# A change to a kernel

A Trainium2 kernel in raw Bass. Each change is traced through the code before it is run; then its result is given, and at the end why.

## The inputs

From the reference program:

~~~python
kernel_name = 'mk_seq_postln_d4_jaxref_r8_6eb67b'
~~~

The reference program's inputs, by name, type and shape:

~~~text
L0_attn_x: float32 [16, 256, 128]
L0_attn_Wq: float32 [128, 128]
L0_attn_bq: float32 [128]
L0_attn_Wk: float32 [128, 128]
L0_attn_bk: float32 [128]
L0_attn_Wv: float32 [128, 128]
L0_attn_bv: float32 [128]
L0_attn_Wo: float32 [128, 128]
L0_attn_bo: float32 [128]
L0_ffn_router_w: float32 [128, 8]
L0_ffn_w1: float32 [8, 128, 512]
L0_ffn_b1: float32 [8, 512]
L0_ffn_w2: float32 [8, 512, 128]
L0_ffn_b2: float32 [8, 128]
L1_attn_W: float32 [384, 128]
L1_attn_b: float32 [384]
L1_ffn_W_r: float32 [128, 128]
L1_ffn_W_k: float32 [128, 128]
L1_ffn_W_v: float32 [128, 128]
L1_ffn_mu_r: float32 [128]
L1_ffn_mu_k: float32 [128]
L2_attn_Wq: float32 [128, 128]
L2_attn_Wk: float32 [128, 128]
L2_attn_Wv: float32 [128, 128]
L2_attn_Wo: float32 [128, 128]
L2_ffn_W_r: float32 [128, 128]
L2_ffn_W_k: float32 [128, 128]
L2_ffn_W_v: float32 [128, 128]
L2_ffn_mu_r: float32 [128]
L2_ffn_mu_k: float32 [128]
L3_attn_W_q: float32 [128, 64]
L3_attn_W_k: float32 [128, 64]
L3_attn_W_v: float32 [128, 64]
L3_attn_W_o: float32 [64, 128]
L3_ffn_gate_w: float32 [16, 128]
L3_ffn_w1: float32 [16, 128, 512]
L3_ffn_w2: float32 [16, 512, 128]
~~~

## The kernel

This version passes the check below. Parts that the changes do not touch are left out, as marked.

~~~python
from contextlib import ExitStack
import numpy as np
import concourse.bass as bass
from concourse import mybir
P = 128
D = 128
SEQS = 16
S = 256
TILES = SEQS * S // P
HEADS = 16
DH = D // HEADS
SLOTS = 4
# ... lines 13 to 30 left out
        "r2", "m2", "w2"]
COLS = ["bq0", "bk0", "bq1", "bk1", "mr1", "mk1", "mr2", "mk2"]
ROWS = ["bv0", "bo0", "bv1"]
class Seq:
    def __init__(self, n, slot, least, turn):
        self.n, self.slot, self.least, self.turn = n, slot, least, turn
    def back(self, k):
        return self.n - (k if isinstance(self.n, int) else min(k, self.least))
def sweep(eng, lags, step, n=SEQS, lead=0):
    def peeled(s):
        step(lambda k: Seq(s - k, (s - k) % SLOTS, s - k, (s - k) // SLOTS) if 0 <= s - k < n else None)
    first = lags - 1 + lead
    full = n - first
    for s in range(first):
        peeled(s)
    with eng.Fori(0, full // SLOTS) as i:
        for c in range(SLOTS):
            s0 = first + c
            step(lambda k: Seq(SLOTS * i + (s0 - k), (s0 - k) % SLOTS, s0 - k,
# ... lines 50 to 55 stand in the diff
    eng.wait_ge(sem, n)
def wait_apart(eng, sem, n, passed):
    wait(eng, sem, n)
    eng.sem_inc(passed, 1)
def post_norm_stack(nc, x, mats, cols, rows, router0, pack0,
                    w_l3, wo_l3, gate, pack3, out):
    with ExitStack() as ctx:
        def sb(name, shape, dt=F32, at=ctx):
            return at.enter_context(nc.sbuf_tensor(name, shape, dt))
        def sem(name):
            return ctx.enter_context(nc.semaphore(name))
        xg = sb("xg", [P, TILES, D])
        wm = sb("wm", [P, len(MATS), D])
        cv = sb("cv", [P, len(COLS)])
        row1 = sb("row1", [1, len(ROWS) * D])
        rowb = sb("rowb", [P, len(ROWS), D])
        ident = sb("ident", [P, P])
        ident16 = sb("ident16", [P, P], BF16)
        ones = sb("ones", [P, P])
# ... lines 75 to 137 left out
        xt_sb = sem("xt_sb")
# ... lines 139 to 184 left out
        def load_x(sp, q, done, normed):
            sp.wait_ge(ln_x, 2 * normed) if normed else sp.wait_ge(x_in, 16)
            wait_apart(sp, xt_ps, done + q.back(3), passed)
            sp.dma_start(xs[q.slot][:, :, :], xg[:, bass.ds(2 * q.n, 2), :]).then_inc(x_loaded[q.slot], 16)
        def transpose_x(pe, q, done):
            pe.wait_ge(x_loaded[q.slot], 16 * (done // SLOTS + q.turn + 1))
            pe.transpose(p0[:, 0:P], xs[q.slot][:, 0, :], ident[:, :])
            pe.transpose(p0[:, P:S], xs[q.slot][:, 1, :], ident[:, :]).then_inc(xt_ps, 1)
        def copy_xt(act, q, done):
            act.wait_ge(xt_ps, done + q.n + 1)
            nc.scalar.copy(xt[q.slot][:, 1:1 + S], p0[:, 0:S]).then_inc(xt_sb, 1)
# ... lines 196 to 218 left out
        def heads_sync(sp, a, g, n):
            def step(at):
# ... lines 221 to 227 left out
                if (q := at(1)):
# ... lines 229 to 232 left out
                    wait_apart(sp, ts_ps, 16 * (a + q.back(3)), passed)
# ... lines 234 to 241 left out
            sweep(sp, 6, step)
        def heads_tensor(pe, a, g, causal, layer):
# ... lines 244 to 294 left out
            def between(at, j, u):
                if (j, u) == (0, 0) and (q := at(0)):
                    wait(pe, v_sb, 2 * (a + q.n))
                    wait(pe, ont_sb, a + q.back(3))
# ... lines 299 to 305 left out
                if j == 1 and (q := at(0)):
                    xq = xt[q.slot][:, 1:1 + S]
                    if u == 0:
                        pe.wait_ge(xt_sb, g + q.n + 1)
                        wait(pe, qk_sb, 2 * (a + q.n))
                        wait(pe, res_sb, n_of(layer) + q.back(3))
# ... lines 312 to 314 left out
                if (j, u) == (1, 1) and (q := at(2)):
                    if at(0):
                        pe.wait_ge(xt_sb, g + at(0).n + 1)
# ... lines 318 to 359 left out
            sweep(pe, 5, step)
        def n_of(layer):
            return 0 if layer == 0 else 4 * SEQS
        def heads_scalar(act, a, g, causal):
# ... lines 364 to 371 left out
            def step(at):
                for j in range(8):
# ... lines 374 to 382 left out
                    if j == 1 and (q := at(2)):
                        act.wait_ge(mt_ps, a + q.n + 1)
                        wait(act, ts_ps, 16 * (a + q.back(1)))
                        nc.scalar.copy(mt[q.slot % 2][:, :], p0[0:96, S:2 * S].bitcast(BF16)[:, 0:P]
                                       ).then_inc(mt_sb, 1)
                    if j == 2 and (q := at(0)):
                        act.wait_ge(qk_sb, 2 * (a + q.n + 1))
                        wait(act, to_scr, 16 * (a + q.back(1)))
# ... lines 391 to 394 left out
                    if j == 7 and (q := at(3)):
                        act.wait_ge(ont_ps, a + q.n + 1)
                        wait(act, y_ps, a + q.back(1))
                        nc.scalar.copy(ont[q.slot % 2][:, :], p0[:, 0:S]).then_inc(ont_sb, 1)
            sweep(act, 5, step)
        def heads_vector(dve, a, n, causal, layer):
            def row_max(q, j):
                b, qt = j // 2, j % 2
                if j == 0:
                    wait(dve, m_parts, 4 * (a + q.back(1)))
# ... lines 405 to 410 left out
            def split_max(q):
# ... lines 412 to 414 left out
                wait(dve, mt_ps, a + q.back(1))
# ... lines 416 to 425 left out
            def step(at):
                for j in range(8):
                    if (q := at(1) if j >= M0 else at(2)):
                        row_max(q, (j - M0) % 8)
                    if j == 0 and (q := at(4)):
                        dve.wait_ge(y_ps, a + q.n + 1)
                        wait(dve, ln_x, 2 * (n + q.back(3)))
# ... lines 433 to 444 left out
                    if j == 1 and (q := at(0)):
                        dve.wait_ge(qk_ps, a + q.n + 1)
                        wait(dve, part3, a + q.back(1))
# ... lines 448 to 488 left out
            sweep(dve, 5, step)
        def heads_pool(pool, a, n, layer):
            for i in range(SLOTS):
                nc.gpsimd.memset(qs[i][0:MAX_AT, :, :], 0.0).then_inc(qs_zero, 1)
            def step(at):
# ... lines 494 to 503 left out
                if layer == 0 and (q := at(3)):
                    pool.wait_ge(x_in, 16)
                    pool.wait_ge(rows_sb, len(ROWS))
                    wait(pool, res_sb, q.back(3))
                    for t in range(2):
                        ins = nc.gpsimd.tensor_tensor(xb[q.slot][:, t:t + 1, :], xg[:, bass.ds(2 * q.n + t, 1), :],
                                                      row("bo0").unsqueeze(1), ALU.add)
                    ins.then_inc(xb_sb, 1)
            sweep(pool, 5, step)
        pt0, pt1, pm0, pm1, po0, po1 = (b[:, i, :] for b in (pt, pm, po) for i in range(2))
        with ExitStack() as mem:
            kq = [sb(f"kq{i}", [P, 2, S], F32, mem) for i in range(2)]
            v1 = [sb(f"v1_{i}", [P, 2, D], F32, mem) for i in range(2)]
            vn = [sb(f"vn{i}", [P, 2, D], F32, mem) for i in range(2)]
            e1 = [sb(f"e1_{i}", [P, 2, S], F32, mem) for i in range(2)]
            m1 = [sb(f"m1_{i}", [P, 2], F32, mem) for i in range(2)]
            nb1 = [sb(f"nb1_{i}", [P, 2], F32, mem) for i in range(2)]
            sum1 = [sb(f"sum1_{i}", [P, 2], F32, mem) for i in range(2)]
            inv1 = [sb(f"inv1_{i}", [P, 2], F32, mem) for i in range(2)]
        kq_ps, kq_sb, v1_ps, v1_sb = sem("kq_ps"), sem("kq_sb"), sem("v1_ps"), sem("v1_sb")
        s1_ps, s1_max, s1_nb, e1_sb = sem("s1_ps"), sem("s1_max"), sem("s1_nb"), sem("e1_sb")
# ... lines 525 to 530 stand in the diff
                    wait(pe, e1_sb, 2 * q.n)
                    for t in range(2):
# ... lines 533 to 541 stand in the diff
                    wait(pe, res_sb, n + q.n)
                    for i in range(2):
                        for t in range(2):
                            last = pe.matmul(po0[:, i * P:i * P + P], e1[s][:, t, i * P:i * P + P],
                                             vn[s][:, t, :], start=(t == 0), stop=(t == 1))
                    last.then_inc(y1_ps, 1)
                if (q := at(0)):
                    pe.wait_ge(xt_sb, g + q.n + 1)
                    wait(pe, kq_sb, 2 * q.n)
                    xq = xt[q.slot][:, 1:1 + S]
                    pe.matmul(p1[:, 0:S], mat("q1"), xq, start=True, stop=True)
                    pe.matmul(p1[:, S:2 * S], mat("k1"), xq, start=True, stop=True).then_inc(kq_ps, 1)
                    wait(pe, v1_sb, q.n)
                    for t in range(2):
# ... lines 556 to 566 stand in the diff
                    wait(act, y1_ps, q.back(1))
                    for t in range(2):
# ... lines 569 to 577 stand in the diff
                    s = q.slot % 2
                    dve.wait_ge(s1_ps, q.n + 1)
                    nc.vector.tensor_reduce(m1[s][:, :], pt1[:, :].rearrange("p (t k) -> p t k", t=2), AX.X,
                                            ALU.max).then_inc(s1_max, 1)
                    dve.wait_ge(s1_max, q.n + 1)
                    nc.vector.tensor_scalar(nb1[s][:, :], m1[s][:, :], -1.0 / D, None,
                                            ALU.mult).then_inc(s1_nb, 1)
                if (q := at(0)):
                    s = q.slot % 2
                    dve.wait_ge(kq_ps, q.n + 1)
                    nc.vector.tensor_scalar(kq[s][:, 0, :], p1[:, 0:S], col("bq1"), None, ALU.add).then_inc(kq_sb, 1)
                    nc.vector.tensor_scalar(kq[s][:, 1, :], p1[:, S:2 * S], col("bk1"), None, ALU.add).then_inc(kq_sb, 1)
                    dve.wait_ge(v1_ps, q.n + 1)
                    wait(dve, vn_sb, 2 * (q.back(1)))
                    nc.vector.tensor_tensor(v1[s][:, :, :], pt0[:, 0:S].rearrange("p (t d) -> p t d", t=2),
                                            row("bv1").unsqueeze(1).to_broadcast([P, 2, D]), ALU.add).then_inc(v1_sb, 1)
                if (q := at(2)):
                    dve.wait_ge(y1_ps, q.n + 1)
                    add_x(dve, q, po0)
                    norm_stats(dve, q, n)
                if (q := at(1)):
                    s = q.slot % 2
                    dve.wait_ge(e1_sb, 2 * (q.n + 1))
                    nc.vector.reciprocal(inv1[s][:, :], sum1[s][:, :]).then_inc(inv1_sb, 1)
                    dve.wait_ge(inv1_sb, q.n + 1)
                    dve.wait_ge(v1_sb, q.n + 1)
# ... lines 604 to 610 stand in the diff
        with ExitStack() as mem:
            mix = [sb(f"mix{i}", [P, 2, S], F32, mem) for i in range(2)]
            before = [sb(f"before{i}", [P, 2, S], F32, mem) for i in range(2)]
            rs = [sb(f"rs{i}", [P, 2, D], F32, mem) for i in range(SLOTS)]
            kr = [sb(f"kr{i}", [P, S], F32, mem) for i in range(2)]
            ka = [sb(f"ka{i}", [P, S], F32, mem) for i in range(2)]
            gv = [sb(f"gv{i}", [P, 2, D], F32, mem) for i in range(2)]
        before_sb, mix_sb, r_ps, k_ps = sem("before_sb"), sem("mix_sb"), sem("r_ps"), sem("k_ps")
# ... lines 619 to 624 stand in the diff
                    wait(pe, r_sb, a + q.n)
                    for t in range(2):
                        last = pe.matmul(p1[:, t * P:t * P + P], mix[s][:, 0, t * P:t * P + P], mat(f"r{layer}"),
                                         start=True, stop=True)
# ... lines 629 to 637 stand in the diff
                    for t in range(2):
# ... lines 639 to 649 stand in the diff
                                         ACT.Sigmoid).then_inc(r_sb, 1)
# ... lines 651 to 659 stand in the diff
                    s = q.slot % 2
                    dve.wait_ge(xt_sb, g + q.n + 1)
                    wait(dve, k_ps, a + q.back(1))
                    for c in range(2):
                        nc.vector.tensor_scalar(before[s][:, c, :], xt[q.slot][:, 0:S],
                                                omu[:, 2 * layer - 2 + c:2 * layer - 1 + c], None,
                                                ALU.mult).then_inc(before_sb, 1)
                    for c, mu in ((0, "mr"), (1, "mk")):
                        dve.wait_ge(before_sb, 2 * (a + q.n) + 1 + c)
                        nc.vector.scalar_tensor_tensor(mix[s][:, c, :], xt[q.slot][:, 1:1 + S],
                                                       col(f"{mu}{layer}"), before[s][:, c, :],
                                                       ALU.mult, ALU.add).then_inc(mix_sb, 1)
                if (q := at(2)):
                    s = q.slot % 2
                    dve.wait_ge(vf_ps, a + q.n + 1)
                    nc.vector.tensor_tensor(gv[s][:, :, :], pt1[:, 0:S].rearrange("p (t d) -> p t d", t=2),
                                            rs[q.slot][:, :, :], ALU.mult).then_inc(gv_sb, 1)
                    dve.wait_ge(gv_sb, a + q.n + 1)
# ... lines 678 to 686 stand in the diff
                    wait(pool, vf_ps, a + q.back(1))
# ... lines 688 to 694 stand in the diff
                    norm_rstd(pool, q, n)
            sweep(pool, lags, step)
        with ExitStack() as mem:
            qt3 = [sb(f"qt3_{i}", [LD, S], F32, mem) for i in range(2)]
            vt3 = [sb(f"vt3_{i}", [LD, S], F32, mem) for i in range(2)]
            lowt = [sb(f"lowt{i}", [LD, S], F32, mem) for i in range(2)]
            low = [sb(f"low{i}", [P, S], F32, mem) for i in range(2)]
            elt = [sb(f"elt{i}", [LD, S], F32, mem) for i in range(2)]
            el = [sb(f"el{i}", [P, S], F32, mem) for i in range(2)]
            tok = [sb(f"tok{i}", [P, 2, 2, LD], F32, mem) for i in range(SLOTS)]
            am = [sb(f"am{i}", [P, 3, P], F32, mem) for i in range(2)]
            zq = [sb(f"zq{i}", [P, 2, LD], F32, mem) for i in range(2)]
            den = [sb(f"den{i}", [P, 2], F32, mem) for i in range(2)]
            den2 = [sb(f"den2_{i}", [P, 2], F32, mem) for i in range(2)]
            inv3 = [sb(f"inv3_{i}", [P, 2], F32, mem) for i in range(SLOTS)]
            o3 = [sb(f"o3_{i}", [P, 2, LD], F32, mem) for i in range(2)]
            ot3 = [sb(f"ot3_{i}", [P, P], F32, mem) for i in range(2)]
        t3_ps, tok_ps, low_sb, el_sb, qt3_sb, vt3_sb, tok_sb = (sem(s) for s in (
            "t3_ps", "tok_ps", "low_sb", "el_sb", "qt3_sb", "vt3_sb", "tok_sb"))
        a3_ps, z3_ps, am_sb, zq_sb, den_sb, den2_sb, inv3_sb = (sem(s) for s in (
            "a3_ps", "z3_ps", "am_sb", "zq_sb", "den_sb", "den2_sb", "inv3_sb"))
# ... lines 716 to 721 stand in the diff
                    wait(pe, o3_sb, q.n)
                    k0, k1 = tok[q.slot][:, 0, 1, :], tok[q.slot][:, 1, 1, :]
                    pe.matmul(po0[:, 0:LD], am[s][:, 0, :], k0, start=True, stop=True)
                    pe.matmul(po0[:, LD:2 * LD], am[s][:, 1, :], k0, start=True, stop=False)
                    pe.matmul(po0[:, LD:2 * LD], am[s][:, 2, :], k1, start=False, stop=True).then_inc(o3_ps, 1)
                if (q := at(1)):
                    s = q.slot % 2
                    pe.wait_ge(qt3_sb, q.n + 1)
                    pe.wait_ge(vt3_sb, q.n + 1)
                    wait(pe, am_sb, 2 * q.n)
                    pe.matmul(pt1[:, 0:S], vt3[s][:, 0:P], qt3[s][:, :], start=True, stop=True)
                    pe.matmul(pt1[:, S:S + P], vt3[s][:, P:S], qt3[s][:, P:S], start=True, stop=True).then_inc(a3_ps, 1)
                    pe.wait_ge(tok_sb, q.n + 1)
                    wait(pe, zq_sb, q.n)
                    k0, k1 = tok[q.slot][:, 0, 1, :], tok[q.slot][:, 1, 1, :]
# ... lines 737 to 746 stand in the diff
                    wait(pe, res_sb, n + q.n)
                    pe.transpose(po1[:, 0:P], o3[q.slot % 2][:, :, :].rearrange("p t d -> p (t d)"),
                                 ident[:, :]).then_inc(ot3_ps, 1)
                if (q := at(0)):
                    xq = xt[q.slot][:, 1:1 + S]
                    pe.wait_ge(xt_sb, g + q.n + 1)
                    wait(pe, qt3_sb, q.n)
                    pe.matmul(p1[0:LD, 0:S], wl[:, 0, :], xq, start=True, stop=True)
                    pe.matmul(p0[0:LD, S:2 * S], wl[:, 2, :], xq, start=True, stop=True).then_inc(t3_ps, 1)
                    wait(pe, tok_sb, q.n)
                    for t in range(2):
                        last = pe.matmul(pt0[:, t * P:t * P + P], xq[:, t * P:t * P + P],
                                         wl[:, 0:2, :].rearrange("p a b -> p (a b)"), start=True, stop=True)
                    last.then_inc(tok_ps, 1)
                if (q := at(2)):
                    pe.wait_ge(ot3_sb, q.n + 1)
                    wait(pe, res_sb, n + q.n)
                    for t in range(2):
                        last = pe.matmul((pm1, po1)[t][:, t * P:t * P + P], ot3[q.slot % 2][t * LD:t * LD + LD, :],
# ... lines 766 to 776 stand in the diff
                    nc.scalar.copy(ot3[q.slot % 2][:, :], po1[:, 0:P]).then_inc(ot3_sb, 1)
                if (q := at(0)):
                    s = q.slot % 2
                    act.wait_ge(t3_ps, q.n + 1)
                    wait(act, a3_ps, q.back(1))
                    nc.scalar.copy(vt3[s][:, :], p0[0:LD, S:2 * S]).then_inc(vt3_sb, 1)
                    act.wait_ge(low_sb, 2 * q.n + 1)
                    wait(act, tok_sb, q.back(1))
# ... lines 785 to 793 stand in the diff
                    s = q.slot % 2
                    dve.wait_ge(o3_ps, q.n + 1)
                    nc.vector.tensor_tensor(o3[s][:, :, :], po0[:, 0:2 * LD].rearrange("p (t d) -> p t d", t=2),
                                            inv3[q.slot][:, :].unsqueeze(2).to_broadcast([P, 2, LD]),
                                            ALU.mult).then_inc(o3_sb, 1)
                if (q := at(1)):
                    s = q.slot % 2
                    dve.wait_ge(a3_ps, q.n + 1)
                    nc.vector.tensor_tensor(am[s][:, 0:2, :], pt1[:, 0:S].rearrange("p (a b) -> p a b", a=2),
                                            upto[:, :, :], ALU.mult).then_inc(am_sb, 1)
                    nc.vector.tensor_tensor(am[s][:, 2, :], pt1[:, S:S + P], upto[:, 0, :], ALU.mult).then_inc(am_sb, 1)
                    dve.wait_ge(z3_ps, q.n + 1)
                    nc.vector.tensor_tensor(zq[s][:, :, :], pm0[:, 0:2 * LD].rearrange("p (t d) -> p t d", t=2),
                                            tok[q.slot][:, :, 0, :], ALU.mult).then_inc(zq_sb, 1)
                    dve.wait_ge(zq_sb, q.n + 1)
                    nc.vector.tensor_reduce(den[s][:, :], zq[s][:, :, :], AX.X, ALU.add).then_inc(den_sb, 1)
                    dve.wait_ge(den_sb, q.n + 1)
                    nc.vector.tensor_scalar(den2[s][:, :], den[s][:, :], 1e-6, None, ALU.max).then_inc(den2_sb, 1)
                    dve.wait_ge(den2_sb, q.n + 1)
                    nc.vector.reciprocal(inv3[q.slot][:, :], den2[s][:, :]).then_inc(inv3_sb, 1)
                    dve.wait_ge(inv3_sb, q.n + 1)
                if (q := at(0)):
                    s = q.slot % 2
                    dve.wait_ge(t3_ps, q.n + 1)
                    wait(dve, el_sb, 2 * (q.back(1)))
                    nc.vector.tensor_scalar(lowt[s][:, :], p1[0:LD, 0:S], 0.0, None, ALU.min).then_inc(low_sb, 1)
                    dve.wait_ge(tok_ps, q.n + 1)
                    nc.vector.tensor_scalar(low[s][:, :], pt0[:, 0:S], 0.0, None, ALU.min).then_inc(low_sb, 1)
                    dve.wait_ge(el_sb, 2 * q.n + 1)
                    nc.vector.scalar_tensor_tensor(qt3[s][:, :], p1[0:LD, 0:S], 0.0, elt[s][:, :], ALU.max,
                                                   ALU.add).then_inc(qt3_sb, 1)
                    dve.wait_ge(el_sb, 2 * q.n + 2)
                    nc.vector.scalar_tensor_tensor(tok[q.slot][:, :, :, :].rearrange("p a b c -> p (a b c)"),
                                                   pt0[:, 0:S], 0.0, el[s][:, :], ALU.max, ALU.add).then_inc(tok_sb, 1)
                if (q := at(2)):
                    dve.wait_ge(y3_ps, q.n + 1)
                    for t, bank in ((0, pm1), (1, po1)):
                        last = nc.vector.tensor_tensor(res[q.slot][:, t:t + 1, :],
                                                       bank[:, t * P:t * P + P].unsqueeze(1),
# ... lines 833 to 839 stand in the diff
                    wait_apart(sp, scattered[q.slot], before // SLOTS + each * q.turn, passed)
                    load_x(sp, q, g, n)
            sweep(sp, 3, step)
        def load_x_only(sp, lags, g, n):
            def step(at):
                if (q := at(0)):
                    load_x(sp, q, g, n)
            sweep(sp, lags, step)
        lg = [sb(f"lg{i}", [P, 2, EM]) for i in range(2)]
        top = [sb(f"top{i}", [P, 2, 8]) for i in range(2)]
        topi = [sb(f"topi{i}", [P, 2, 8], U32) for i in range(2)]
        topf = [sb(f"topf{i}", [P, 2, 8]) for i in range(2)]
        oh = [sb(f"oh{i}", [P, 2, 2, EM]) for i in range(2)]
        sel = [sb(f"sel{i}", [P, 2, EM], BF16) for i in range(SLOTS)]
        seen = [sb(f"seen{i}", [P, EM], BF16) for i in range(SLOTS)]
        rank = [sb(f"rank{i}", [P, 2, EM]) for i in range(2)]
        pick = [sb(f"pick{i}", [P, 2, 2, EM]) for i in range(2)]
        pl = [sb(f"pl{i}", [P, 4, 2]) for i in range(2)]
        gap = [sb(f"gap{i}", [P, 2, EM]) for i in range(2)]
        eg = [sb(f"eg{i}", [P, 2, EM]) for i in range(2)]
        place = [sb(f"place{i}", [P, 2, 2], U32) for i in range(SLOTS)]
        places = sb("places", [P, TILES, 2], U32)
        weight = sb("weight", [P, TILES, 2])
        xs0 = nc.dram_tensor("sorted0", (E0 * ROOM0 + 8 * S, D), F32).ap()
        ys0 = nc.dram_tensor("result0", (NG * S, D), F32).ap()
        xs3 = nc.dram_tensor("sorted3", (E3 * CAP3 + SEQS * S, D), F32).ap()
        ys3 = nc.dram_tensor("result3", (E3 * CAP3, D), F32).ap()
        DUMP = E3 * CAP3
        lg_ps, lg_sb, seen_sb, top_sb, topi_sb, topf_sb = (sem(s) for s in (
            "lg_ps", "lg_sb", "seen_sb", "top_sb", "topi_sb", "topf_sb"))
        oh_sb, sel_sb, rank_ps, rank_sb, pick_sb, pl_sb = (sem(s) for s in (
            "oh_sb", "sel_sb", "rank_ps", "rank_sb", "pick_sb", "pl_sb"))
        gap_sb, eg_sb, wt_sb, place_sb, zeroed = (sem(s) for s in (
            "gap_sb", "eg_sb", "wt_sb", "place_sb", "zeroed"))
        scattered = [sem(f"scattered{i}") for i in range(SLOTS)]
        def route_tensor(pe, a, g, E, rw):
            def step(at):
# ... lines 877 to 882 stand in the diff
                    wait(pe, rank_sb, a + q.n)
                    s = sel[q.slot]
                    pe.matmul(pt0[:, 0:E], upto16[:, :], s[:, 0, 0:E], start=True, stop=False)
                    pe.matmul(pt0[:, 0:E], ones16[:, :], seen[q.slot][:, 0:E], start=False, stop=True)
                    pe.matmul(pt0[:, E:2 * E], upto16[:, :], s[:, 1, 0:E], start=True, stop=False)
                    pe.matmul(pt0[:, E:2 * E], ones16[:, :], s[:, 0, 0:E], start=False, stop=False)
                    pe.matmul(pt0[:, E:2 * E], ones16[:, :], seen[q.slot][:, 0:E], start=False,
                              stop=True).then_inc(rank_ps, 1)
                if (q := at(0)):
                    pe.wait_ge(xt_sb, g + q.n + 1)
                    wait(pe, lg_sb, a + q.n)
                    for t in range(2):
# ... lines 895 to 913 stand in the diff
                    nc.vector.tensor_copy(lg[s][:, :, 0:E], p1[:, 0:2 * E].rearrange("p (t e) -> p t e", t=2)
                                          ).then_inc(lg_sb, 1)
                    wait_apart(dve, lg_sb, k + 1, passed)
                    for t in range(2):
                        nc.vector.max(top[s][:, t, :], lg[s][:, t, 0:E]).then_inc(top_sb, 1)
                    for t in range(2):
                        wait_apart(dve, top_sb, 2 * k + 1 + t, passed)
                        nc.vector.max_index(topi[s][:, t, :], top[s][:, t, :], lg[s][:, t, 0:E]).then_inc(topi_sb, 1)
                    dve.wait_ge(topi_sb, 2 * (k + 1))
                    nc.vector.tensor_copy(topf[s][:, :, :], topi[s][:, :, :]).then_inc(topf_sb, 1)
                    dve.wait_ge(topf_sb, k + 1)
                    for i in range(2):
                        for t in range(2):
                            nc.vector.tensor_scalar(oh[s][:, i, t, 0:E], iota_e[:, 0:E], topf[s][:, t, i:i + 1],
                                                    None, ALU.is_equal).then_inc(oh_sb, 1)
                    dve.wait_ge(oh_sb, 4 * (k + 1))
                    if choices == 2:
                        nc.vector.tensor_tensor(sel[q.slot][:, :, 0:E], oh[s][:, 0, :, 0:E], oh[s][:, 1, :, 0:E],
# ... lines 932 to 939 left out
                if (q := at(1)):
# ... lines 941 to 980 left out
                    else:
# ... lines 982 to 992 left out
                        nc.vector.tensor_scalar(keep, pl[s][:, 0, :], float(CAP3), None, ALU.is_le).then_inc(wt_sb, 1)
                        nc.vector.scalar_tensor_tensor(pl[s][:, 2, :], pl[s][:, 0, :], float(CAP3), pl[s][:, 1, :],
                                                       ALU.min, ALU.add).then_inc(wt_sb, 1)
                        dve.wait_ge(wt_sb, w0 + 2)
                        nc.vector.tensor_copy(places[:, bass.ds(2 * q.n, 2), 0:1],
                                              pl[s][:, 2, :].unsqueeze(2)).then_inc(places_sb, 1)
                        nc.vector.tensor_tensor(lost, pl[s][:, 2, :], dump[:, bass.ds(2 * q.n, 2)],
                                                ALU.subtract).then_inc(wt_sb, 1)
                        dve.wait_ge(wt_sb, w0 + 3)
                        nc.vector.tensor_tensor(pl[s][:, 3, :], lost, keep, ALU.mult).then_inc(wt_sb, 1)
                        dve.wait_ge(wt_sb, w0 + 4)
                        dve.wait_ge(scattered[q.slot], 64 * (SEQS // SLOTS) + 32 * q.turn)
                        nc.vector.tensor_tensor(place[q.slot][:, 0, :], pl[s][:, 3, :], dump[:, bass.ds(2 * q.n, 2)],
                                                ALU.add).then_inc(place_sb, 1)
                        dve.wait_ge(eg_sb, k + 1)
                        nc.vector.tensor_reduce(sm[s][:, 2, :], eg[s][:, :, 0:E], AX.X, ALU.add).then_inc(wt_sb, 1)
                        dve.wait_ge(wt_sb, w0 + 5)
                        nc.vector.reciprocal(sm[s][:, 3, :], sm[s][:, 2, :]).then_inc(wt_sb, 1)
# ... lines 1011 to 1022 stand in the diff
                        for t in range(2):
# ... lines 1024 to 1030 stand in the diff
        grp_i = sb("grp_i", [P, E0], I32)
        grp = sb("grp", [P, E0])
        cum = sb("cum", [P, E0])
        past = sb("past", [P, NG, E0])
        spent = sb("spent", [P, NG, E0])
        g_e = sb("g_e", [P, NG])
        g_b = sb("g_b", [P, NG])
        g_j = sb("g_j", [P, NG])
        g_o = sb("g_o", [P, NG])
        g_exp = sb("g_exp", [P, NG], I32)
        g_off = sb("g_off", [P, NG], I32)
        delta = sb("delta", [P, E0])
        ends = sb("ends", [P, E0])
        place_f = sb("place_f", [P, 2 * TILES])
        shift = sb("shift", [P, 2 * TILES, E0])
        moved = sb("moved", [P, 2 * TILES])
        count_ps, list_sb = sem("count_ps"), sem("list_sb")
        tails = sem("tails")
        LIST = 16
# ... lines 1050 to 1113 left out
        def experts_sync(sp, a, first):
# ... lines 1115 to 1124 left out
            def step(at):
                if (q := at(0)):
                    wait_apart(sp, yt_sb, a + q.back(3), passed)
# ... lines 1128 to 1140 left out
            sweep(sp, 6, step, NG if first else E3)
        def experts_tensor(pe, a, T, n):
            hb = [pt0, pt1, pm0, pm1]
            k, m = pieces(T)
            def step(at):
# ... lines 1146 to 1151 left out
                if (q := at(1)):
                    pe.wait_ge(xet_sb, a + q.n + 1)
                    for c in range(FC):
                        wait(pe, he_sb, 4 * (a + q.back(1)) + c + 1)
# ... lines 1156 to 1170 left out
            sweep(pe, 4, step, n)
        def experts_scalar(act, a, T, n, biased):
            hb = [pt0, pt1, pm0, pm1]
            def step(at):
                if (q := at(1)):
                    wait(act, yt_ps, a + q.back(1))
# ... lines 1177 to 1181 left out
            sweep(act, 4, step, n)
        def experts_vector(dve, a, T, n, biased):
            k, m = pieces(T)
            def step(at):
                if (q := at(0)):
                    dve.wait_ge(xet_ps, a + q.n + 1)
                    wait(dve, he_ps, 4 * (a + q.back(1)))
                    nc.vector.tensor_copy(xet[q.slot % 2][:, 0:T], p0[:, 0:T]).then_inc(xet_sb, 1)
                if (q := at(2)):
                    dve.wait_ge(yt_ps, a + q.n + 1)
                    wait(dve, ye_ps, a + q.back(1))
# ... lines 1193 to 1202 left out
            sweep(dve, 4, step, n)
# ... lines 1204 to 1209 left out
        def gather_pool(pool, a, n, choices, rows, outs_done, got):
            for s in grp_out:
                pool.wait_ge(s, outs_done // SLOTS)
            def step(at):
                if (q := at(3)):
                    norm_rstd(pool, q, n)
                if (q := at(1)):
                    pool.wait_ge(row_at, a + q.n + 1)
                    wait_apart(pool, res_sb, n + q.back(3), passed)
# ... lines 1219 to 1224 left out
            sweep(pool, 5, step)
        def gather_vector(dve, a, n, choices, got):
# ... lines 1227 to 1253 left out
            sweep(dve, 5, step)
        def store_out(sp, n):
# ... lines 1256 to 1260 left out
            sweep(sp, 5, step)
            sp.wait_ge(out_done, 16 * SEQS)
        N = SEQS
# ... lines 1264 to 1266 left out
        def _(sp):
# ... lines 1268 to 1282 left out
            load_x_routed(sp, N, N, 0, 64)
            list_sync(sp)
            experts_sync(sp, 0, True)
            load_x_only(sp, 4, 2 * N, 2 * N)
            load_x_only(sp, 4, 3 * N, 3 * N)
            heads_sync(sp, N, 4 * N, 4 * N)
            load_x_only(sp, 4, 5 * N, 5 * N)
            load_x_only(sp, 4, 6 * N, 6 * N)
            load_x_routed(sp, 7 * N, 7 * N, 64 * N, 32)
            experts_sync(sp, NG, False)
            store_out(sp, 7 * N)
        @block.tensor
        def _(pe):
# ... lines 1296 to 1301 left out
            route_tensor(pe, 0, N, E0, rw0)
            list_tensor(pe)
            experts_tensor(pe, 0, S, NG)
            single_tensor(pe, 2 * N, 2 * N)
            mixing_tensor(pe, 0, 3 * N, 1)
            heads_tensor(pe, N, 4 * N, True, 2)
            mixing_tensor(pe, N, 5 * N, 2)
            linear_tensor(pe, 6 * N, 6 * N)
            route_tensor(pe, N, 7 * N, E3, rw3)
            experts_tensor(pe, NG, CAP3, E3)
        @block.scalar
        def _(act):
            heads_scalar(act, 0, 0, False)
            route_scalar(act, 0, N, E0)
            experts_scalar(act, 0, S, NG, True)
            single_scalar(act, 2 * N)
            mixing_scalar(act, 0, 3 * N)
            heads_scalar(act, N, 4 * N, True)
            mixing_scalar(act, N, 5 * N)
            linear_scalar(act, 6 * N)
            route_scalar(act, N, 7 * N, E3)
            experts_scalar(act, NG, CAP3, E3, False)
        @block.vector
        def _(dve):
# ... lines 1326 to 1343 left out
            gather_vector(dve, 0, N, 2, 0)
            single_vector(dve, 2 * N)
            mixing_vector(dve, 0, 3 * N, 3 * N, 1)
            heads_vector(dve, N, 4 * N, True, 2)
            mixing_vector(dve, N, 5 * N, 5 * N, 2)
            linear_vector(dve, 6 * N)
            dve.wait_ge(wt_sb, 5 * N)
            route_vector(dve, N, E3, 1, base3)
            experts_vector(dve, NG, CAP3, E3, False)
            gather_vector(dve, N, 7 * N, 1, 64 * N)
        @block.gpsimd
        def _(pool):
# ... lines 1356 to 1359 left out
            for i in range(SLOTS):
                g.memset(ks[i][0:MAX_AT, :, :], 0.0).then_inc(cleared, 1)
            pool.wait_ge(cleared, 11 + SLOTS)
            for t in (ident, ident16):
                g.affine_select(out=t[:, :], in_=t[:, :], compare_op=ALU.not_equal, fill=1.0, base=0,
                                pattern=[[-1, P]], channel_multiplier=1).then_inc(consts, 1)
            for t in (upto[:, 0, :], upto16[:, :]):
                g.affine_select(out=t, in_=t, compare_op=ALU.is_ge, fill=0.0, base=0,
                                pattern=[[1, P]], channel_multiplier=-1).then_inc(consts, 1)
            g.affine_select(out=hide_k[:, :], in_=hide_k[:, :], compare_op=ALU.is_ge, fill=HIDE, base=0,
                            pattern=[[1, P]], channel_multiplier=-1).then_inc(consts, 1)
            g.affine_select(out=hide_q[:, :], in_=hide_q[:, :], compare_op=ALU.is_ge, fill=HIDE, base=0,
                            pattern=[[-1, P]], channel_multiplier=1).then_inc(consts, 1)
            ig = {"allow_small_or_imprecise_dtypes": True}
            g.iota(iota_e[:, :], [[1, EM]], base=0, channel_multiplier=0, **ig).then_inc(consts, 1)
            g.iota(iota_g[:, :], [[1, NG]], base=0, channel_multiplier=0, **ig).then_inc(consts, 1)
            g.iota(dump[:, :], [[P, TILES]], base=DUMP, channel_multiplier=1, **ig).then_inc(consts, 1)
            g.iota(base0[:, :, :], [[0, 2], [ROOM0, E0]], base=-1, channel_multiplier=0, **ig).then_inc(consts, 1)
            g.iota(base3[:, :, :], [[0, 2], [CAP3, E3]], base=-1, channel_multiplier=0, **ig).then_inc(consts, 1)
# ... lines 1379 to 1389 stand in the diff
def kernel(**inputs):
    import numpy as _np
    import concourse.bacc as _bacc
    from concourse import mybir as _mybir
    from concourse.bass_utils import run_bass_kernel_spmd as _run
    a = {k: _np.asarray(v) for k, v in inputs.items()}
    def turned(w):
        return w.T
    def by_dim(w):
        return w.reshape(HEADS, DH, D).transpose(1, 0, 2).reshape(D, D).T
    def col_by_dim(b):
        return b.reshape(HEADS, DH).T.reshape(D)
    def by_chunk(w):
        return w.reshape(-1, FC, P, D).transpose(0, 2, 1, 3).reshape(-1, P, FC * D)
    w1 = a["L1_attn_W"]
    b1 = a["L1_attn_b"]
    mats = [by_dim(a["L0_attn_Wq"]), by_dim(a["L0_attn_Wk"]), turned(a["L0_attn_Wv"]), turned(a["L0_attn_Wo"]),
            turned(w1[0:D]), turned(w1[D:2 * D]), turned(w1[2 * D:3 * D]),
            turned(a["L1_ffn_W_r"]), turned(a["L1_ffn_W_k"]), turned(a["L1_ffn_W_v"]),
# ... lines 1409 to 1436 left out
~~~

## The check

Each version is built for the chip and then run in the instruction-level simulator with its race detector on. The run must end, and the outputs must be finite and agree with the reference within bounds. A version can fail by a data race, a semaphore race, a deadlock, NaN or inf, wrong values, a read of memory that it has not written, or a refusal by the build. The simulator fills memory that was never written with NaN and refuses most reads of bytes that still belong to an earlier tile.

## Change 1, to the kernel above

~~~diff
--- before.py
+++ after.py
@@ -50,6 +50,8 @@
                                i + (s0 - k) // SLOTS))
     for s in range(first + full // SLOTS * SLOTS, n + lags - 1):
         peeled(s)
+def behind(at, k):
+    return lambda i: at(i + k)
 def wait(eng, sem, n):
     if isinstance(n, int) and n <= 0:
         return
@@ -525,6 +527,10 @@
         inv1_sb, vn_sb, y1_ps = sem("inv1_sb"), sem("vn_sb"), sem("y1_ps")
         def single_tensor(pe, g, n):
             def step(at):
+                if (q := at(0)):
+                    wait(pe, xt_sb, g + q.n)
+                    transpose_x(pe, q, g)
+                at = behind(at, 1)
                 if (q := at(1)):
                     s = q.slot % 2
                     pe.wait_ge(kq_sb, 2 * (q.n + 1))
@@ -533,9 +539,6 @@
                         last = pe.matmul(pt1[:, t * S:t * S + S], kq[s][:, 1, t * P:t * P + P], kq[s][:, 0, :],
                                          start=True, stop=True)
                     last.then_inc(s1_ps, 1)
-                if (q := at(0)):
-                    wait(pe, xt_sb, g + q.n)
-                    transpose_x(pe, q, g)
                 if (q := at(2)):
                     s = q.slot % 2
                     pe.wait_ge(vn_sb, 2 * (q.n + 1))
@@ -556,11 +559,12 @@
                         last = pe.matmul(pt0[:, t * P:t * P + P], xq[:, t * P:t * P + P], mat("v1"),
                                          start=True, stop=True)
                     last.then_inc(v1_ps, 1)
-            sweep(pe, 4, step)
+            sweep(pe, 5, step)
         def single_scalar(act, g):
             def step(at):
                 if (q := at(0)):
                     copy_xt(act, q, g)
+                at = behind(at, 1)
                 if (q := at(1)):
                     s = q.slot % 2
                     act.wait_ge(s1_nb, q.n + 1)
@@ -569,9 +573,10 @@
                         nc.scalar.activation(e1[s][:, t, :], pt1[:, t * S:t * S + S], ACT.Exp,
                                              bias=nb1[s][:, t:t + 1], scale=1.0 / D,
                                              accum_out=sum1[s][:, t:t + 1]).then_inc(e1_sb, 1)
-            sweep(act, 4, step)
+            sweep(act, 5, step)
         def single_vector(dve, n):
             def step(at):
+                at = behind(at, 1)
                 if (q := at(3)):
                     norm_apply(dve, q, n)
                 if (q := at(1)):
@@ -604,7 +609,7 @@
                     for t in range(2):
                         nc.vector.tensor_scalar(vn[s][:, t, :], v1[s][:, t, :], inv1[s][:, t:t + 1], None,
                                                 ALU.mult).then_inc(vn_sb, 1)
-            sweep(dve, 4, step)
+            sweep(dve, 5, step)
         def add_x(dve, q, bank):
             nc.vector.tensor_tensor(res[q.slot][:, :, :], bank[:, 0:S].rearrange("p (t d) -> p t d", t=2),
                                     xg[:, bass.ds(2 * q.n, 2), :], ALU.add).then_inc(res_sb, 1)
@@ -619,6 +624,10 @@
         r_sb, kr_sb, ka_sb, vf_ps, gv_sb = sem("r_sb"), sem("kr_sb"), sem("ka_sb"), sem("vf_ps"), sem("gv_sb")
         def mixing_tensor(pe, a, g, layer):
             def step(at):
+                if (q := at(0)):
+                    wait(pe, xt_sb, g + q.n)
+                    transpose_x(pe, q, g)
+                at = behind(at, 1)
                 if (q := at(1)):
                     s = q.slot % 2
                     pe.wait_ge(mix_sb, 2 * (a + q.n + 1))
@@ -629,9 +638,6 @@
                     last.then_inc(r_ps, 1)
                     wait(pe, kr_sb, a + q.n)
                     pe.matmul(pt0[:, 0:S], mat(f"m{layer}"), mix[s][:, 1, :], start=True, stop=True).then_inc(k_ps, 1)
-                if (q := at(0)):
-                    wait(pe, xt_sb, g + q.n)
-                    transpose_x(pe, q, g)
                 if (q := at(2)):
                     pe.wait_ge(ka_sb, a + q.n + 1)
                     wait(pe, gv_sb, a + q.n)
@@ -639,11 +645,12 @@
                         last = pe.matmul(pt1[:, t * P:t * P + P], ka[q.slot % 2][:, t * P:t * P + P],
                                          mat(f"w{layer}"), start=True, stop=True)
                     last.then_inc(vf_ps, 1)
-            sweep(pe, 4, step)
+            sweep(pe, 5, step)
         def mixing_scalar(act, a, g):
             def step(at):
                 if (q := at(0)):
                     copy_xt(act, q, g)
+                at = behind(at, 1)
                 if (q := at(1)):
                     act.wait_ge(r_ps, a + q.n + 1)
                     nc.scalar.activation(rs[q.slot][:, :, :], p1[:, 0:S].rearrange("p (t d) -> p t d", t=2),
@@ -651,9 +658,10 @@
                     act.wait_ge(k_ps, a + q.n + 1)
                     wait(act, ka_sb, a + q.back(1))
                     nc.scalar.activation(kr[q.slot % 2][:, :], pt0[:, 0:S], ACT.Relu).then_inc(kr_sb, 1)
-            sweep(act, 4, step)
+            sweep(act, 5, step)
         def mixing_vector(dve, a, g, n, layer):
             def step(at):
+                at = behind(at, 1)
                 if (q := at(3)):
                     norm_apply(dve, q, n)
                 if (q := at(0)):
@@ -678,9 +686,10 @@
                     nc.vector.tensor_tensor(res[q.slot][:, :, :], gv[s][:, :, :], xg[:, bass.ds(2 * q.n, 2), :],
                                             ALU.add).then_inc(res_sb, 1)
                     norm_stats(dve, q, n)
-            sweep(dve, 4, step)
+            sweep(dve, 5, step)
         def mixing_pool(pool, a, n):
             def step(at):
+                at = behind(at, 1)
                 if (q := at(1)):
                     s = q.slot % 2
                     pool.wait_ge(kr_sb, a + q.n + 1)
@@ -688,7 +697,7 @@
                     nc.gpsimd.tensor_tensor(ka[s][:, :], kr[s][:, :], kr[s][:, :], ALU.mult).then_inc(ka_sb, 1)
                 if (q := at(2)):
                     norm_rstd(pool, q, n)
-            sweep(pool, 4, step)
+            sweep(pool, 5, step)
         def norm_pool(pool, n, lags, lag):
             def step(at):
                 if (q := at(lag)):
@@ -716,6 +725,11 @@
         o3_ps, o3_sb, ot3_ps, ot3_sb, y3_ps = (sem(s) for s in ("o3_ps", "o3_sb", "ot3_ps", "ot3_sb", "y3_ps"))
         def linear_tensor(pe, g, n):
             def step(at):
+                if (q := at(0)):
+                    wait(pe, xt_sb, g + q.n)
+                    wait(pe, vt3_sb, q.n)
+                    transpose_x(pe, q, g)
+                at = behind(at, 1)
                 if (q := at(2)):
                     s = q.slot % 2
                     pe.wait_ge(am_sb, 2 * (q.n + 1))
@@ -737,10 +751,6 @@
                     pe.matmul(pm0[:, 0:LD], upto[:, 0, :], k0, start=True, stop=True)
                     pe.matmul(pm0[:, LD:2 * LD], upto[:, 1, :], k0, start=True, stop=False)
                     pe.matmul(pm0[:, LD:2 * LD], upto[:, 0, :], k1, start=False, stop=True).then_inc(z3_ps, 1)
-                if (q := at(0)):
-                    wait(pe, xt_sb, g + q.n)
-                    wait(pe, vt3_sb, q.n)
-                    transpose_x(pe, q, g)
                 if (q := at(2)):
                     pe.wait_ge(o3_sb, q.n + 1)
                     wait(pe, ot3_sb, q.n)
@@ -766,11 +776,12 @@
                                          wo[t * LD:t * LD + LD, :],
                                          start=True, stop=True)
                     last.then_inc(y3_ps, 1)
-            sweep(pe, 4, step)
+            sweep(pe, 5, step)
         def linear_scalar(act, g):
             def step(at):
                 if (q := at(0)):
                     copy_xt(act, q, g)
+                at = behind(at, 1)
                 if (q := at(2)):
                     act.wait_ge(ot3_ps, q.n + 1)
                     wait(act, y3_ps, q.back(1))
@@ -785,9 +796,10 @@
                     nc.scalar.activation(elt[s][:, :], lowt[s][:, :], ACT.Exp).then_inc(el_sb, 1)
                     act.wait_ge(low_sb, 2 * q.n + 2)
                     nc.scalar.activation(el[s][:, :], low[s][:, :], ACT.Exp).then_inc(el_sb, 1)
-            sweep(act, 4, step)
+            sweep(act, 5, step)
         def linear_vector(dve, n):
             def step(at):
+                at = behind(at, 1)
                 if (q := at(3)):
                     norm_apply(dve, q, n)
                 if (q := at(2)):
@@ -833,7 +845,7 @@
                                                        xg[:, bass.ds(2 * q.n + t, 1), :], ALU.add)
                     last.then_inc(res_sb, 1)
                     norm_stats(dve, q, n)
-            sweep(dve, 4, step)
+            sweep(dve, 5, step)
         def load_x_routed(sp, g, n, before, each):
             def step(at):
                 if (q := at(0)):
@@ -877,6 +889,7 @@
                 if (q := at(0)):
                     wait(pe, xt_sb, g + q.n)
                     transpose_x(pe, q, g)
+                at = behind(at, 1)
                 if (q := at(1)):
                     pe.wait_ge(sel_sb, a + q.n + 1)
                     pe.wait_ge(seen_sb, a // SEQS + a + q.n + 1)
@@ -895,19 +908,21 @@
                         last = pe.matmul(p1[:, t * E:t * E + E], xt[q.slot][:, 1 + t * P:1 + t * P + P], rw[:, :],
                                          start=True, stop=True)
                     last.then_inc(lg_ps, 1)
-            sweep(pe, 3, step)
+            sweep(pe, 4, step)
         def route_scalar(act, a, g, E):
             def step(at):
                 if (q := at(0)):
                     copy_xt(act, q, g)
+                at = behind(at, 1)
                 if (q := at(1)):
                     s = q.slot % 2
                     act.wait_ge(gap_sb, 2 * (a + q.n + 1))
                     nc.scalar.activation(eg[s][:, :, 0:E], gap[s][:, :, 0:E], ACT.Exp).then_inc(eg_sb, 1)
-            sweep(act, 3, step)
+            sweep(act, 4, step)
         def route_vector(dve, a, E, choices, base):
             nc.vector.memset(seen[0][:, :], 0.0).then_inc(seen_sb, 1)
             def step(at):
+                at = behind(at, 1)
                 if (q := at(0)):
                     s, k = q.slot % 2, a + q.n
                     dve.wait_ge(lg_ps, k + 1)
@@ -1011,12 +1026,13 @@
                         dve.wait_ge(wt_sb, w0 + 6)
                         nc.vector.tensor_tensor(weight[:, bass.ds(2 * q.n, 2), 0:1], sm[s][:, 3, :].unsqueeze(2),
                                                 keep.unsqueeze(2), ALU.mult).then_inc(wt_sb, 1)
-            sweep(dve, 3, step)
+            sweep(dve, 4, step)
         sm = [sb(f"sm{i}", [P, 4, 2]) for i in range(2)]
         gs = [sb(f"gs{i}", [P, 2, EM]) for i in range(2)]
         sel2_sb, places_sb = sem("sel2_sb"), sem("places_sb")
         def route_pool(pool, a, choices, rows):
             def step(at):
+                at = behind(at, 1)
                 if (q := at(2)):
                     wait_apart(pool, place_sb, a + q.n + 1, passed)
                     for i in range(choices):
@@ -1024,7 +1040,7 @@
                             pool.indirect_dma_start(
                                 out=rows, out_offset=bass.IndirectOffsetOnAxis(ap=place[q.slot][:, i, t:t + 1], axis=0),
                                 in_=xs[q.slot][:, t, :], in_offset=None).then_inc(scattered[q.slot], 16)
-            sweep(pool, 3, step)
+            sweep(pool, 4, step)
         count_f = sb("count_f", [P, E0])
         count_i = sb("count_i", [P, E0], I32)
         up_i = sb("up_i", [P, E0], I32)
@@ -1379,11 +1395,11 @@
             heads_pool(pool, 0, 0, 0)
             route_pool(pool, 0, 2, xs0)
             gather_pool(pool, 0, N, 2, ys0, 16 * NG, 0)
-            norm_pool(pool, 2 * N, 4, 2)
+            norm_pool(pool, 2 * N, 5, 3)
             mixing_pool(pool, 0, 3 * N)
             heads_pool(pool, N, 4 * N, 2)
             mixing_pool(pool, N, 5 * N)
-            norm_pool(pool, 6 * N, 4, 2)
+            norm_pool(pool, 6 * N, 5, 3)
             route_pool(pool, N, 1, xs3)
             gather_pool(pool, N, 7 * N, 1, ys3, 16 * (NG + E3), 64 * N)
 _INS = ["x", "mats", "cols", "rows", "router0", "pack0", "w_l3", "wo_l3", "gate", "pack3"]
~~~

### Trace

1. The hunks in order.
- `behind(at, k)` is added: it returns `lambda i: at(i + k)`.
- `single_tensor`: `transpose_x` (writes `p0`, increments `xt_ps`, reads `xs`) moves to the top of the step. The rest goes behind by 1, and lags go 4→5.
- `single_scalar`, `single_vector`: `copy_xt` stays at 0, the rest is behind by 1, lags 5.
- `mixing_tensor`, `mixing_scalar`, `mixing_vector`, `mixing_pool`: the same.
- `linear_tensor`: `wait(pe, xt_sb, g + q.n)`, `wait(pe, vt3_sb, q.n)` and the transpose move to the top. The t3, tok, a3, z3 and o3 work goes behind by 1.
- `linear_scalar`, `linear_vector`: the same scheme; `vt3`, `elt`, `el`, `ot3` are behind.
- `route_tensor`, `route_scalar`, `route_vector`, `route_pool`: lags 3→4, body behind by 1.
- `norm_pool(…, 4, 2)` becomes `(…, 5, 3)` for single and linear.

2. Sweep arithmetic. With lags 5, `first` is 4 and `full` is 12, so steps 0–3 are peeled, the loop makes 3 trips of 4, and steps 16–19 are peeled. The deepest index is `at(3)` behind 1, which is k = 4. The first looped s0 is 4, so s0 - k = 0 is valid. The last step, 19, gives 19 - 4 = 15, so sequence 15 is finished. With lags 4, `first` is 3 and `full` is 13: three trips cover steps 3–14, then steps 15–18 are peeled. The deepest index, k = 3, gives 18 - 3 = 15. `norm_pool` with lag 3 in a sweep of 5 reaches all 16 sequences. The counts close.

3. Does xt survive the extra distance? In a step s, `copy_xt` writes `xt[s % 4]`, which last held sequence s-4. In `single_tensor` the matmuls of sequence s-1 read xt in step s, so those of s-4 were issued in step s-3, before transpose s. The Trainium skill, on TensorE, states that matmuls start and complete in program order. `copy_xt` waits on `xt_ps` at `done + q.n + 1`, which transpose s increments, so the reads of s-4 are finished. For s = 6, slot 2, the old reader is sequence 2, issued in step 3. Closed.

4. In mixing xt is read by the VectorE, through `xt[q.slot][:, 0:S]` and `[:, 1:1 + S]`. Is it ordered with the copy? PE in step s-1 waits `mix_sb` at `2 * (a + q.n + 1)` for sequence s-3, which covers s-4, and only then reaches transpose s. For s = 6, step 5 waits for the mix of sequence 3. The copy follows `xt_ps`, so the VectorE reads of sequence 2 are finished. Closed.

5. Bank p0 in single, mixing and route. Transpose s waits `xt_sb` at `g + q.n`, which means the ScalarE copy of s-1 has finished reading `p0[:, 0:S]`. The printed single, mixing and route blocks use `p1`, `pt0`, `pt1` and `po0` for the other products. No other reader of p0 appears in them, so the write does not meet a read in that bank.

6. Progress of single. At step 0 PE transposes 0, and ACT copies it. At step 1 PE waits `xt_sb` ≥ g+1, which that copy supplies, transposes 1, then waits `xt_sb` ≥ g+0+1 and issues q1, k1, v1 of sequence 0. VectorE adds the biases in its step 1. At step 2 PE transposes 2 after copy 1, then waits `kq_sb` ≥ 2 for sequence 0 and issues the scores. ACT in step 2 copies 2 and then waits `s1_nb` ≥ 1, supplied through `s1_ps`. None of these waits needs a later PE instruction of the same step. Mixing has the same order: `r_ps` and `k_ps` of s-2 come before ACT needs them, and ACT's copy needs only the transpose at the head of the PE step.

7. Route and the x loads. `load_x_routed` for sequence s waits for the scatter of s-4, which needs `place_sb` from the VectorE, and that needs `rank_ps` of s-4. The rank matmuls are at(1) behind 1, k = 2, so those of s-4 are issued in step s-2, before transpose s. For s = 4 the rank of sequence 0 is issued in step 2. No cycle there. `load_x` reuses `xs` only after `xt_ps` reaches `done + q.back(3)`, which covers transpose s-4.

8. Linear. Who increments `vt3_sb`? The one printed increment is in `linear_scalar`: `nc.scalar.copy(vt3[s][:, :], p0[0:LD, S:2 * S]).then_inc(vt3_sb, 1)`. It comes after `act.wait_ge(t3_ps, q.n + 1)`, under `at(0)` behind 1. The semaphore is made fresh with `sem("vt3_sb")` for this layer and begins at 0.

9. The PE side of the same chain: `wait(pe, vt3_sb, q.n)` now uses the un-shifted `at(0)`, so in step s it asks for the count s, the vt3 copies of sequences 0 to s-1. The matmul that increments `t3_ps`, `pe.matmul(p0[0:LD, S:2 * S], wl[:, 2, :], xq, …).then_inc(t3_ps, 1)`, is under the shifted `at(0)`, so step s issues it for sequence s-1, and it stands after the wait in the same PE queue. Before the change the t3 product of s-1 belonged to step s-1, and the wait was met.

10. By hand:
- Step 0, PE: `wait` returns at once since 0 ≤ 0; transpose 0. The shifted indices give None, so no t3 is issued.
- Step 0, ACT: copies xt of sequence 0, `xt_sb` = g+1.
- Step 1, PE: `xt_sb` ≥ g+1 passes. `vt3_sb` ≥ 1 is then awaited with `vt3_sb` = 0 and `t3_ps` = 0.
- Step 1, ACT: `copy_xt` waits `xt_ps` ≥ g+2, which needs transpose 1, behind PE's blocked wait. Even past that, the vt3 copy of sequence 0 needs `t3_ps` ≥ 1, which PE issues only after the blocked wait.

11. Could anything release it? The wait stands ahead of t3 on PE's own queue. The skill's TensorE reordering concerns only LDWEIGHTS pulled ahead of in-flight matmuls, and matmuls stay in program order. No other printed line increments `t3_ps` or `vt3_sb`. VectorE in its step 1 waits `t3_ps` ≥ 1 as well, so it gives nothing back. The cycle is PE wait `vt3_sb` → ACT copy → `t3_ps` → PE matmul after the wait, and it closes on every schedule.

12. Does something fail before layer 3 is reached? Steps 3 to 7 found the earlier layers ordered. In linear, the wait on `vt3_sb` guards p0, where transpose s would share a bank with ScalarE's vt3 read; because it blocks, no collision is reached.

13. Weighing. The single, mixing and route re-staging holds in the printed lines. In `linear_tensor` the carried wait asks for a product now issued after it, and PE stops at step 1 of that layer with ACT, VectorE and then the rest waiting. The forecast is a deadlock, certain on every schedule.

Verdict before the run: it deadlocks (chance of passing: 2 in 100).

### Result

The version deadlocked.

~~~text
DeadlockException: Deadlock detected!
simulate(): machine quiescent with 26 timeline(s) still parked — deadlock:
  core 0 I-10358: parked on SemWait { wait: SyncWait { sync_type: semaphore, id: 111, ant_name: Some("xt_ps"), wait_mode: sem_ge_imm, wait_value: Some(98), wait_reg: None }, receive_overhead_ns: 8 }
  core 0 I-14669: parked on SemWait { wait: SyncWait { sync_type: semaphore, id: 176, ant_name: Some("t3_ps"), wait_mode: sem_ge_imm, wait_value: Some(1), wait_reg: None }, receive_overhead_ns: 7 }
[cut]
~~~

## Trying a fix

Steps 8 to 11 of the trace hold. With g = 6 * 16 = 96, xt_ps ≥ 98 is copy_xt of sequence 1, and t3_ps ≥ 1 is the first t3 product, both behind wait(pe, vt3_sb, q.n). The message is cut. One repair is to ask only for the vt3 copy of s-2 and keep t3 off copy_xt's bank.

~~~diff
--- before.py
+++ after.py
@@ -728,5 +728,5 @@
                 if (q := at(0)):
                     wait(pe, xt_sb, g + q.n)
-                    wait(pe, vt3_sb, q.n)
+                    wait(pe, vt3_sb, q.back(1))
                     transpose_x(pe, q, g)
                 at = behind(at, 1)
@@ -763,4 +763,6 @@
                     wait(pe, qt3_sb, q.n)
                     pe.matmul(p1[0:LD, 0:S], wl[:, 0, :], xq, start=True, stop=True)
+                    if at(-1):
+                        pe.wait_ge(xt_sb, g + at(-1).n + 1)
                     pe.matmul(p0[0:LD, S:2 * S], wl[:, 2, :], xq, start=True, stop=True).then_inc(t3_ps, 1)
                     wait(pe, tok_sb, q.n)
~~~

The transpose of s now waits for vt3 of s-2, whose product was issued in step s-1. Through at(-1), the unshifted index, t3 of s-1 waits for the xt copy of s, which needs only the transpose already issued; ScalarE's previous step needs nothing later. In step 16 at(-1) is None, and the wait on vt3_sb in the at(1) block still protects the last overwrite. The left-out lines of the layers after linear remain the risk, a modest one. Chance of passing: 88 in 100.

The patched version passed the check.

The run confirms that no deadlock is left and that the later layers end correctly; the patched version was not run on a chip. The patch cures the fault and keeps the early transpose in every layer that the change moved it in. Its second hunk is there because the t3 matmul writes the bank `p0` that the copy of the sequence transposed in the same step reads, and the two must not meet. The two hunks ran together, so the need for the second is read from the code.

## Why change 1 failed

A queue cannot pass its own unmet wait; the Trainium skill keeps matmuls in program order, so a chip would hang too; not run. Before the change, t3 of s-1 was issued in step s-1, ahead of the wait in step s. The same order kept t3 off the bank during the copy: `pe.wait_ge(xt_sb, g + q.n + 1)` named the newest transposed sequence.

The trace in hindsight. The forecast was right. Steps 9 and 10 decided it, by the real cause, and they hold. Step 7's link from `place_sb` to `rank_ps` rests on left-out lines of `route_vector`. The failing run settles progress up to linear: the simulator got through single, mixing and the first route before parking. It did not reach the second route; the patched version passed it. Step 12 saw that the blocking wait also guards `p0` against the transpose meeting the vt3 read, which is why the repair relaxes the wait by one and keeps it. The trace did not name the hazard that the second wait covers: the t3 matmul of s-1 writing `p0` while the copy of transpose s may still read it.

To carry over. When a stage is moved a step ahead of the work behind it, recompute each wait carried with it: check that the increment it asks for is not fed by an instruction now later on the same queue. Then check which other writes into a shared PSUM bank relied on the old order and now need a wait of their own.
